# A change to a kernel

A Trainium2 kernel in raw Bass. Each change is traced through the code before it is run; then its result is given, and at the end why.

## The inputs

From the reference program:

~~~python
kernel_name = 'mk_sandwich_d1_jaxref_r4_190b6e'
_drawn_inputs = setup_inputs
def setup_inputs(seed: int=0):
    np.random.seed(seed)
    _w = jnp.asarray
    def _L0_attn_setup():
        import jax, jax.numpy as jnp
        import numpy as np
        H = 16
        def rotate_half(x):
            x1 = x[..., ::2]
            x2 = x[..., 1::2]
            return jnp.concatenate((-x2, x1), axis=-1)
        def rope_cache(n, hd):
            freqs = 10000.0 ** (-jnp.arange(0, hd, 2, dtype=jnp.float32) / hd)
            angles = jnp.arange(n, dtype=jnp.float32)[:, None] * freqs
            sin = jnp.sin(angles)
            cos = jnp.cos(angles)
            sin = jnp.stack([sin, sin], axis=-1).reshape(n, hd)
            cos = jnp.stack([cos, cos], axis=-1).reshape(n, hd)
            return (sin, cos)
        key = jax.random.key(seed)
        k1, k2, k3 = jax.random.split(key, 3)
        dim, inner = (256, 256)
        x = jax.random.normal(k1, (2, 512, dim), dtype=jnp.float32)
        w_qkv = jax.random.normal(k2, (dim, 3 * inner), dtype=jnp.float32) * dim ** (-0.5)
        w_out = jax.random.normal(k3, (inner, dim), dtype=jnp.float32) * inner ** (-0.5)
        b_out = jnp.zeros((dim,), dtype=jnp.float32)
        return {'x': x, 'w_qkv': w_qkv, 'w_out': w_out, 'b_out': b_out}
    _L0_attn_in = _L0_attn_setup()
    def _L0_ffn_setup():
        import jax, jax.numpy as jnp
        import numpy as np
        TOP_K = 2
        key = jax.random.key(seed)
        ks = jax.random.split(key, 7)
        B, L, D, H, E, S = (2, 512, 256, 128, 16, 512)
        s = lambda fan_in: (1.0 / np.sqrt(fan_in)).astype(np.float32)
        return {'x': jax.random.normal(ks[0], (B, L, D), jnp.float32), 'gate_w': jax.random.normal(ks[1], (E, D), jnp.float32) * s(D), 'w1': jax.random.normal(ks[2], (E, H, D), jnp.float32) * s(D), 'w2': jax.random.normal(ks[3], (E, D, H), jnp.float32) * s(H), 'sfc1': jax.random.normal(ks[4], (S, D), jnp.float32) * s(D), 'sfc2': jax.random.normal(ks[5], (S, D), jnp.float32) * s(D), 'sfc3': jax.random.normal(ks[6], (D, S), jnp.float32) * s(S)}
    _L0_ffn_in = _L0_ffn_setup()
    _d = {'L0_attn_x': _L0_attn_in['x'], 'L0_attn_w_qkv': _L0_attn_in['w_qkv'], 'L0_attn_w_out': _L0_attn_in['w_out'], 'L0_attn_b_out': _L0_attn_in['b_out'], 'L0_ffn_gate_w': _L0_ffn_in['gate_w'], 'L0_ffn_w1': _L0_ffn_in['w1'], 'L0_ffn_w2': _L0_ffn_in['w2'], 'L0_ffn_sfc1': _L0_ffn_in['sfc1'], 'L0_ffn_sfc2': _L0_ffn_in['sfc2'], 'L0_ffn_sfc3': _L0_ffn_in['sfc3']}
    _x0 = _d['L0_attn_x']
    _d['L0_attn_x'] = jax.random.normal(jax.random.fold_in(jax.random.key(seed), 1), (8, 512, 256), dtype=_x0.dtype)
    del _x0
    return _d
def setup_inputs(seed=0):
    import zlib
    import numpy as np
    out = dict(_drawn_inputs(seed))
    spreads = {'L0_attn_b_out': (0.0, 0.1)}
    factors = {}
    for name, (base, spread) in spreads.items():
        noise = np.random.default_rng([zlib.crc32(name.encode()), seed]).standard_normal(out[name].shape)
        drawn = base * np.exp(spread * noise) if base else spread * noise
        out[name] = jnp.asarray(drawn.astype(out[name].dtype))
    for name, factor in factors.items():
        out[name] = (out[name] * factor).astype(out[name].dtype)
    return out
~~~

## The kernel

This version passes the check below. Parts that the changes do not touch are left out, as marked.

~~~python
import math
import concourse.bass as bass
from concourse import mybir
from contextlib import ExitStack
B, N, D, H, HD = 8, 512, 256, 16, 16
P = 128
QT = N // P
DC = D // P
GH = 4
ROW = D + 2
PADS = 2 * B * N
NT = B * QT
E, HID = 16, 128
S = 512
SC = S // P
# ... lines 16 to 22 left out
CHUNKS = ALL // N + 2
# ... lines 24 to 28 left out
U32 = mybir.dt.uint32
# ... lines 30 to 33 left out
def attention(nc, ctx, x_in, w_qkv, cos_in, sin_in, ident_in, turns, rows_in, split, later_weights, X, O_rows, ident, pad,
              banks, held_parts, qk, v_first, halves, norm_parts, ahead):
    def sb(name, shape, dt=F32):
        return ctx.enter_context(nc.sbuf_tensor(name, shape, dt))
    def sem(name):
        return ctx.enter_context(nc.semaphore(name))
    w_hi, w_lo, xt_hi, xt_lo = held_parts
    stats, meanvar, vareps, rstd = norm_parts
    cos = sb("cos", [P, QT, HD])
    sin = sb("sin", [P, QT, HD])
# ... lines 44 to 50 stand in the diff
    xn = scratch[:, :].rearrange("p (t d) -> p t d", d=D)
    rope_a, rope_b = scratch[:, 0:2 * D], scratch[:, 2 * D:4 * D]
    v_aug = [v_first, sb("v_aug1", [P, QT, H, 2 * HD])]
    turned_hi = [sb(f"turned_hi{k}", [P, N], F32R) for k in "qk"]
    turned_lo = [sb(f"turned_lo{k}", [P, N], F32R) for k in "qk"]
    q_st = [sb(f"q_st{i}", [P, 4, N], F32R) for i in range(3)]
    k_st = [sb(f"k_st{i}", [P, 4, N], F32R) for i in range(3)]
    probs_all = sb("probs", [P, 4, 2, N])
    probs = [[probs_all[:, 2 * k + p, :, :] for p in range(2)] for k in range(2)]
    w_raw = probs_all[:, 0:2, :, :].rearrange("p a b n -> p (a b n)")[:, 0:DC * 3 * D].rearrange("p (c n) -> p c n", c=DC)
    turned = turns[0:4 * N, :].rearrange("(j k c p a) d -> j k c p (a d)", j=2, k=2, c=2, a=2)
    negmax = [sb(f"negmax{i}", [P, QT, GH]) for i in range(2)]
    parts = sb("parts", [P, 2, 2, 2, QT])
    part_r = sb("part_r", [P, QT, GH], F32R)
    max_rows = sb("max_rows", [GH * 2 * QT, P], F32R)
    turned_av, o_blocks = sb("turned_av", [P, N]), sb("o_blocks", [P, N // 32, 32])
    rden = sb("rden", [P, N // 32])
    score, ring, av, misc = banks[0], banks[1:3], banks[3], banks[4]
    DOUBLE = NGT * 8 - 14
# ... lines 70 to 77 stand in the diff
        sem(x) for x in "var_done rstd_done xn_done xt_ps xth_done xtl_done".split())
    qk_ps, qk_out, v_ps, v_done, rope_part, rope_part_v, rope_sum, qk_done = (
        sem(x) for x in "qk_ps qk_out v_ps v_done rope_part rope_part_v rope_sum qk_done".split())
    turn_ps, high_done, low_done, nat_ps, max_done, nm_hi, nm_done = (
        sem(x) for x in "turn_ps high_done low_done nat_ps max_done nm_hi nm_done".split())
    mt_ps, mt_done, sc_ps, exp_done, av_ps, av_read, rden_done, on_done, o_done = (
        sem(x) for x in "mt_ps mt_done sc_ps exp_done av_ps av_read rden_done on_done o_done".split())
    chunk_high, chunk_low = (sem(x) for x in "chunk_high chunk_low".split())
    chunk_in, chunk_out = ([sem(f"{x}{i}") for i in range(2)] for x in ("chunk_in", "chunk_out"))
    stored, placed = ([sem(f"{x}{k}") for k in "qk"] for x in ("stored", "placed"))
    max_placed = [sem(f"max_placed{i}") for i in range(2)]
    x_v = x_in.rearrange("b (t p) d -> p (b t) d", p=P)
    w_v = w_qkv.rearrange("(c p) n -> p c n", p=P)
    FIRST_CHUNK = 2
    FILLED_AT = (4, 8, 12, 16)
    chunk_at = lambda G: G - FIRST_CHUNK if 0 <= G - FIRST_CHUNK < CHUNKS else None
    LEAD = 14
    ROUNDS = [(G, r) for G in range(-5, NGT) for r in range(8)]
    TAIL = [(NGT, r) for r in range(4)]
    def natural_at(G, r):
        n = G * 8 + r + LEAD
        return (n // 8, n // 4 % 2, n % 4) if 0 <= n < NGT * 8 else None
    def av_at(G, r):
        if r % 2:
            return None
        Ga, kt = (G, r // 2 - 1) if r else (G - 1, QT - 1)
        return (Ga, kt) if 0 <= Ga < NGT else None
    places = [misc[:, :], av[:, :], score[:, 0, :], score[:, 1, :], *(ring[i][:, a, :] for i in range(2) for a in range(2))]
    AHEAD_OF_ROUNDS = [
# ... lines 107 to 113 stand in the diff
    STEADY = {(0, 1): ("v", 4, 0), (0, 5): ("turn", 4, 0), (0, 7): ("turn", 4, 1), (1, 1): ("v", 3, 1), (1, 5): ("xt", 7, 0),
              (1, 7): ("xt", 7, 1), (2, 1): ("turn", 2, 2), (2, 5): ("turn", 2, 3), (2, 7): ("qk", 6, 0), (3, 1): ("qk", 5, 1),
              (3, 5): ("qk", 5, 2), (3, 7): ("qk", 5, 3)}
    def misc_at(G, r):
        if r == 3:
            return ("m", G + 1, 0) if 0 <= G + 1 < NGT else None
        if (G % NG, r) not in STEADY:
            return None
        what, ahead, n = STEADY[G % NG, r]
        b = (G + ahead) // NG
        if not 1 <= b < B or b == 1 and what in ("xt", "qk"):
# ... lines 125 to 128 left out
    def number(Gn, p, t):
        return Gn * 8 + p * 4 + t
    def rope_products(engine, t, raw, a, b, done):
        heads = lambda x: x.rearrange("p (h d) -> p h d", d=HD)
        src = heads(raw)
        c = cos[:, t, :].unsqueeze(1).broadcast_to([P, 2 * H, HD])
        engine.tensor_tensor(heads(a), src, c, ALU.mult).then_inc(done, 1)
        for half in range(2):
# ... lines 137 to 158 stand in the diff
        sp.dma_start(ident[:, :], ident_in).then_inc(tables, 16)
        sp.dma_start(cos[:, :, :], cos_in.rearrange("(t p) d -> p t d", p=P)).then_inc(tables, 16)
        sp.dma_start(sin[:, :, :], sin_in.rearrange("(t p) d -> p t d", p=P)).then_inc(tables, 16)
        sp.dma_start(X[:, QT:2 * QT, :], x_v[:, QT:2 * QT, :]).then_inc(x_second, 16)
        experts_t, w_out, gate_t, b_out = later_weights
        split_v = split.rearrange("c p a k r -> c k p a r")
        def load_chunk(c):
            if c > 1:
                sp.wait_ge(chunk_out[c % 2], 32 * (c // 2))
            if c < CHUNKS - 2:
                sp.dma_start(chunk[c % 2], experts_t[:, c * N:(c + 1) * N]).then_inc(chunk_in[c % 2], 16)
            elif c == CHUNKS - 2:
                heads = w_out.rearrange("(a g d) f -> g a d f", a=2, d=HD)
                for g in range(GH):
                    sp.dma_start(chunk[c % 2][32 * g:32 * g + 32, :], heads[g]).then_inc(chunk_in[c % 2], 16)
            else:
                sp.dma_start(chunk[c % 2][:, 0:D], gate_t).then_inc(chunk_in[c % 2], 16)
                sp.dma_start(chunk[c % 2][:, D:2 * D], b_out[None, :].broadcast_to([P, D])).then_inc(chunk_in[c % 2], 16)
        def store_chunk(c):
            sp.wait_ge(chunk_low, c + 1)
            for k, src in enumerate((chunk_hi[c % 2].bitcast(F32), chunk[c % 2])):
                sp.dma_start(split_v[c, k], src.rearrange("p (a r) -> p a r", r=P)).then_inc(chunk_out[c % 2], 16)
        def store(J, kind):
            for part, (src, done) in enumerate(((turned_hi, high_done), (turned_lo, low_done))):
                sp.wait_ge(done, J * 2 + kind + 1)
                sp.dma_start(turned[J % 2, kind, part], src[kind][:, :].bitcast(F32)).then_inc(stored[kind], 16)
        def place_maxima(G):
            sp.wait_ge(mt_done, G + 1)
# ... lines 187 to 208 stand in the diff
            later = 1 <= b < B
            if turn == 1 and later:
                store(2 * b, 1)
            if turn == 2 and later:
                store(2 * b + 1, 0)
            if 0 <= G + 1 < NGT:
                place_maxima(G + 1)
            if G == -1:
                for b in range(5, B):
                    sp.dma_start(X[:, b * QT:(b + 1) * QT, :], x_v[:, b * QT:(b + 1) * QT, :]).then_inc(x_rest, 16)
            if turn == 1 and later:
                place(sp, 2 * b, 1)
            if turn == 3 and later:
                place(sp, 2 * b + 1, 1)
# ... lines 223 to 228 left out
            if G in FILLED_AT:
                n = E // len(FILLED_AT)
                at = E * REGION + FILLED_AT.index(G) * n * P
                sp.dma_start(rows_in[at:at + n * P, :].rearrange("(s p) d -> p s d", p=P),
                             pad[:, :].unsqueeze(1).broadcast_to([P, n, ROW])).then_inc(filled, 16)
            if turn == 0 and later:
                place(sp, 2 * b, 0)
            if turn == 2 and later:
                store(2 * b + 1, 1)
                place(sp, 2 * b + 1, 0)
            if G == NGT - 4:
                for i in range(2):
                    sp.wait_ge(chunk_out[i], 32 * (CHUNKS // 2))
                sp.wait_ge(v_ps, 2 * B)
                sp.wait_ge(turn_ps, 4 * B)
                sp.wait_ge(av_ps, (B - 1) * NG * QT)
                ahead["sync"](sp)
        sp.wait_ge(filled, 16 * len(FILLED_AT))
# ... lines 247 to 259 stand in the diff
                pool.wait_ge(xn_done, b * QT)
            nc.gpsimd.tensor_tensor(rstd[:, :], vareps[:, :], halves[:, :], ALU.pow).then_inc(rstd_done, 1)
        def rotated(b, t):
            n = b * QT + t
            pool.wait_ge(qk_out, copied(b, t))
            if n > 0:
                pool.wait_ge(qk_done, n)
            if b > 1 and t == 0:
# ... lines 268 to 271 left out
        def rope_add(b, t, elsewhere=len(FIRST_BY_VECTOR)):
            n = b * QT + t
            pool.wait_ge(rope_part, (n - elsewhere) * 3 + 3)
            nc.gpsimd.tensor_tensor(qk[b % 2][:, t, :], rope_a, rope_b, ALU.add).then_inc(qk_done, 1)
        def max_split(Gn):
            of_pairs = lambda x: x[:, :, :].rearrange("p t (r a) -> p t r a", a=2)
            maxima = of_pairs(negmax[Gn % 2])
            part = lambda c: parts[:, :, c, :, :].rearrange("p a r t -> p t r a")
            pool.wait_ge(max_done, Gn * 8 + 8)
            if Gn > 0:
                pool.wait_ge(mt_ps, Gn)
            nc.gpsimd.tensor_copy(of_pairs(part_r), maxima).then_inc(nm_hi, 1)
            pool.wait_ge(nm_hi, Gn + 1)
            nc.gpsimd.tensor_copy(part(0), of_pairs(part_r).bitcast(F32)).then_inc(nm_done, 1)
            nc.gpsimd.tensor_tensor(part(1), maxima, of_pairs(part_r).bitcast(F32), ALU.subtract).then_inc(nm_done, 1)
        def chunk_rest(c):
            pool.wait_ge(chunk_high, c + 1)
# ... lines 289 to 294 stand in the diff
        for t in range(QT):
            if t == QT - 1:
                max_split(0)
            rotated(1, t)
            rope_add(1, t)
        for G in range(NGT):
            b = (G + 6) // NG
            if G % NG == 3 and b < B:
# ... lines 303 to 320 left out
    def scalar_engine(act):
        def a_job(b, what, n, bank=misc):
# ... lines 323 to 325 left out
                    act.wait_ge(v_ps, b * 2)
                nc.scalar.copy(xt_hi[:, n, :], bank[:, :]).then_inc(xth_done, 1)
            if what == "qk":
                act.wait_ge(qk_ps, b * QT + n + 1)
                if b * QT + n > 1:
                    act.wait_ge(qk_done, b * QT + n - 1)
                nc.scalar.copy(qk_raw[n % 2][:, :], bank[:, :]).then_inc(qk_out, 1)
            if what == "v":
# ... lines 334 to 339 stand in the diff
            act.wait_ge(turn_ps, J * 2 + kind + 1)
            if J > 0:
                act.wait_ge(stored[kind], 32 * J)
            nc.scalar.copy(turned_hi[kind][:, :], bank[:, :]).then_inc(high_done, 1)
        def misc_job(what, Gm, p):
            if what == "turn":
                turned_high(Gm, p)
            elif what == "m":
# ... lines 348 to 351 left out
            else:
                a_job(Gm, what, p)
        def operand_done():
            act.wait_ge(v_ps, 2 * B)
            act.wait_ge(o_done, 2 * DC)
        act.wait_ge(w_loaded, 16)
        nc.scalar.copy(w_hi[:, :, :], w_raw[:, :, :]).then_inc(w_hi_done, 1)
        act.wait_ge(ones_v, 1)
# ... lines 360 to 366 stand in the diff
        for G, r in ROUNDS:
            if G >= 0:
                R = G * 8 + r
                before = G * QT + r // 2 - 1
                if before > 0:
                    act.wait_ge(av_ps, before)
                for a in range(2):
                    act.wait_ge(sc_ps, R * 2 + a + 1)
                    nc.scalar.activation(probs[r // 2 % 2][r % 2][:, a, :], score_of(R)[:, a, :], ACT.Exp,
                                         scale=HD ** -0.5).then_inc(exp_done, 1)
            if misc_at(G, r):
                misc_job(*misc_at(G, r))
            if (G, r) == (-1, 3):
                what, b, n, place_of = AHEAD_OF_ROUNDS[-1]
                a_job(b, what, n, places[place_of])
            if r == 4 and chunk_at(G - 1) is not None:
                c = chunk_at(G - 1)
                act.wait_ge(chunk_in[c % 2], 16 * (c // 2 + 1 + (0, 3, 1)[max(c - CHUNKS + 3, 0)]))
                nc.scalar.copy(chunk_hi[c % 2], chunk[c % 2]).then_inc(chunk_high, 1)
            ahead["scalar"](act, G, r, operand_done)
    def vector_engine(dve):
# ... lines 388 to 397 left out
        def norm_apply(b, t):
            if t == 0:
                dve.wait_ge(rstd_done, b + 1)
                if b > 0:
                    dve.wait_ge(qk_done, b * QT)
                if b > 0:
                    dve.wait_ge(xt_ps, b * DC)
            nc.vector.tensor_scalar(xn[:, t, :], X[:, b * QT + t, :], meanvar[:, t, 0:1], rstd[:, t:t + 1],
                                    ALU.subtract, ALU.mult).then_inc(xn_done, 1)
# ... lines 407 to 410 left out
        def turned_low(J, kind, bank=misc):
            dve.wait_ge(high_done, J * 2 + kind + 1)
            nc.vector.tensor_tensor(turned_lo[kind][:, :], bank[:, :], turned_hi[kind][:, :].bitcast(F32),
                                    ALU.subtract).then_inc(low_done, 1)
        def row_max(Gn, p, t):
            dve.wait_ge(nat_ps, number(Gn, p, t) + 1)
            if t == 0 and p == 0 and Gn > 1:
                dve.wait_ge(nm_done, (Gn - 1) * 2)
            nc.vector.tensor_reduce(negmax[Gn % 2][:, t, 2 * p:2 * p + 2], ring[t % 2][:, :, :], AX.X, ALU.max,
                                    negate=True).then_inc(max_done, 1)
        def turn_values(Gn):
            dve.wait_ge(av_ps, Gn * QT + QT)
            if Gn > 0:
                dve.wait_ge(on_done, Gn)
            nc.vector.transpose(turned_av[:, :], av[:, :]).then_inc(av_read, 1)
            dve.wait_ge(av_read, Gn + 1)
            nc.vector.reciprocal(rden[:, :], turned_av[:, HD::2 * HD]).then_inc(rden_done, 1)
        def normalise(Gn):
            half = Gn % 2
            dve.wait_ge(rden_done, Gn + 1)
            if Gn > 1 and half == 0:
                dve.wait_ge(o_done, Gn // 2)
            nc.vector.tensor_tensor(
                o_blocks[:, :, half * HD:(half + 1) * HD],
                turned_av[:, :].rearrange("p (q j) -> p q j", j=2 * HD)[:, :, 0:HD],
                rden[:, :].unsqueeze(2).broadcast_to([P, N // 32, HD]), ALU.mult).then_inc(on_done, 1)
        def turn_back(Gn):
            b, c = Gn // NG, Gn % NG // 2
            dve.wait_ge(on_done, Gn + 1)
# ... lines 440 to 454 stand in the diff
        for t in range(QT):
            norm_stats(1, t)
        norm_aggregate(1)
        dve.wait_ge(tables, 48)
        for i, t in enumerate(FIRST_BY_VECTOR):
            dve.wait_ge(qk_ps, t + 1)
            if i > 1:
                dve.wait_ge(rope_sum, i - 1)
            pa, pb = (probs[1][i % 2][:, k, :] for k in range(2))
            rope_products(nc.vector, t, places[2 + t], pa, pb, rope_part_v)
            dve.wait_ge(rope_part_v, i * 3 + 3)
            nc.vector.tensor_tensor(qk[0][:, t, :], pa, pb, ALU.add).then_inc(rope_sum, 1)
# ... lines 467 to 469 left out
        for t in range(QT):
            norm_apply(1, t)
        for what, J, n, place_of in AHEAD_OF_ROUNDS[DC:]:
            if what == "xt":
                xt_low(J, n, places[place_of])
            if what == "turn":
                turned_low(J, n, places[place_of])
        for G, r in ROUNDS + TAIL:
# ... lines 478 to 490 left out
            if norm_at(G) == 2 and r == 0:
                dve.wait_ge(x_third, 16 * 3)
            if norm_at(G) == 5 and r == 0:
                dve.wait_ge(x_rest, 16 * (B - 5))
# ... lines 495 to 498 left out
            if norm_at(G) is not None and r == 7:
                for t in range(QT):
                    norm_apply(norm_at(G), t)
            ahead["vector"](dve, G, r)
    def tensor_engine(pe):
        def a_job(b, what, n, bank=misc):
# ... lines 505 to 511 left out
            if what == "qk":
                if n == 0:
                    pe.wait_ge(xtl_done, b * DC + DC)
                tiles, cols, width = [n], slice(0, 2 * D), 2 * D
            else:
                tiles, cols, width = [2 * n, 2 * n + 1], slice(2 * D, 3 * D), D
            terms = [(k, t, c, x, w) for k, t in enumerate(tiles) for c in range(DC)
                     for x, w in ((xt_lo, w_hi), (xt_hi, w_lo), (xt_hi, w_hi))]
            for j, (k, t, c, x, w) in enumerate(terms):
                last = nc.tensor.matmul(bank[:, k * width:(k + 1) * width], x[:, c, t * P:(t + 1) * P], w[:, c, cols],
                                        start=j == 0, stop=j == len(terms) - 1, skip_group_check=True)
            last.then_inc(qk_ps if what == "qk" else v_ps, 1)
        def misc_free(job):
            if job not in MISC_BEFORE:
                pe.wait_ge(qk_out, copied(1, 2))
                return
            what, Gm, n = MISC_BEFORE[job]
            if what == "turn":
                pe.wait_ge(low_done, Gm * 2 + n + 1)
            elif what == "m":
                pe.wait_ge(mt_done, Gm + 1)
            elif what == "xt":
                pe.wait_ge(xtl_done, Gm * DC + n + 1)
            elif what == "qk":
# ... lines 536 to 538 left out
        def turn_job(J, kind, bank=misc):
            b, half = J // 2, J % 2
            pe.wait_ge(qk_done, b * QT + QT)
            for t in range(QT):
                last = nc.tensor.transpose(bank[:, t * P:(t + 1) * P], qk[b % 2][:, t, (2 * kind + half) * P:(2 * kind + half + 1) * P],
                                           ident[:, :])
            last.then_inc(turn_ps, 1)
        def misc_job(job):
            what, Gm, p = job
            misc_free(job)
            if what == "turn":
                turn_job(Gm, p)
            elif what == "m":
                pe.wait_ge(nm_done, Gm * 2 + 2)
                nc.tensor.transpose(misc[0:GH * 2 * QT, 0:P], parts[:, :, :, :, :].rearrange("p a c r t -> p (a c r t)"),
                                    ident[:, :]).then_inc(mt_ps, 1)
            else:
                a_job(Gm, what, p)
# ... lines 557 to 563 stand in the diff
                pe.wait_ge(low_done, 4)
            q, k = operands(Gn, p)
            half = ring[t % 2]
            for a in range(2):
                rows = slice(64 * a, 64 * a + 48)
                last = nc.tensor.matmul(half[:, a, :], q[rows, t * P:(t + 1) * P], k[rows, :],
                                        start=True, stop=True)
            last.then_inc(nat_ps, 1)
        def scores(G, p, kt, a):
# ... lines 573 to 577 left out
            elif R > DOUBLE:
                pe.wait_ge(exp_done, R * 2 - 3 + a)
            elif R > 0:
                pe.wait_ge(exp_done, R * 2 - 1 + a)
            elif a == 0:
                pe.wait_ge(qk_out, copied(1, 1))
            q, k = operands(G, p)
            rows = slice(64 * a, 64 * a + 64)
            nc.tensor.matmul(score_of(R)[:, a, :], k[rows, kt * P:(kt + 1) * P], q[rows, :], start=True, stop=True).then_inc(sc_ps, 1)
        def attend(G, kt):
# ... lines 588 to 590 left out
                pe.wait_ge(v_done, b * 2 + 1)
                if G == 0:
                    pe.wait_ge(qk_out, copied(1, 3))
                if G > 0:
                    pe.wait_ge(av_read, G)
            if kt == QT // 2:
                pe.wait_ge(v_done, b * 2 + 2)
            for i in range(GH):
# ... lines 599 to 604 stand in the diff
        def job_ahead(what, b, n, place_of):
            if what == "qk" and b == 0 and n == 0:
                pe.wait_ge(w_split, 1)
            if what == "xt" and b == 1:
                pe.wait_ge(v_done, n + 1)
            if what == "turn":
# ... lines 611 to 618 stand in the diff
            if natural_at(G, r):
                natural_scores(*natural_at(G, r))
            if 0 <= G < NGT:
                scores(G, r % 2, r // 2, 1)
            if av_at(G, r):
# ... lines 624 to 631 stand in the diff
def run_block(nc, sync=None, gpsimd=None, scalar=None, vector=None, tensor=None):
    with nc.Block() as block:
        if sync:
            block.sync(sync)
        if gpsimd:
            block.gpsimd(gpsimd)
        if scalar:
            block.scalar(scalar)
# ... lines 640 to 643 left out
def products(nc, out_ap, pieces, first=True, last=True):
    n = 3 * len(pieces)
    terms = [pair for st, mv in pieces for pair in ((st[1], mv[0]), (st[0], mv[1]), (st[0], mv[0]))]
    for k, (a, b) in enumerate(terms):
# ... lines 648 to 653 left out
def feed_forward(nc, ctx, iota_in, upper_in, split, rows_in, rows_out, out, X, O_rows, ident, pad, before):
    def sb(name, shape, dt=F32):
        return ctx.enter_context(nc.sbuf_tensor(name, shape, dt))
    def sem(name):
        return ctx.enter_context(nc.semaphore(name))
# ... lines 659 to 662 left out
    turned_o = [sb(f"{x}1", [P, DC, N], F32R) for x in ("t_hi", "t_lo")]
    halves = sb("halves", [P, QT])
# ... lines 665 to 668 left out
    base, power, result = (sb("row_" + x, [P, 2, QT]) for x in ("base", "power", "result"))
    with ExitStack() as for_attention:
        qk = [for_attention.enter_context(nc.sbuf_tensor(f"qk{i}", [P, QT, 2 * D], F32)) for i in range(2)]
        v_first = for_attention.enter_context(nc.sbuf_tensor("v_aug0", [P, QT, H, 2 * HD], F32))
    shared = sb("shared", [P, (ALL - S1) // P, 2, P], F32R)
    wide_bank = lambda name: ctx.enter_context(nc.psum_tensor(name, [P, 2, N], F32))
    banks = [wide_bank("scores"), wide_bank("ring0"), wide_bank("ring1")]
    banks += [ctx.enter_context(nc.psum_tensor(x, [P, N], F32)) for x in ("av", "misc")]
    pairs = projected[:, :, :, :].rearrange("p k c n -> p (k c n)")
    upper_r, ones_r, ident_r = (pairs[:, 4 * N + i * P:4 * N + (i + 1) * P] for i in range(3))
    small = pairs[:, 0:2 * N * 2].rearrange("p (a k r) -> p a k r", k=2, r=P)
# ... lines 680 to 682 left out
    split_v = split.rearrange("c p a k r -> p c a k r")
# ... lines 684 to 688 left out
    asem = lambda name: sem("a_" + name)
    tr_s, hi_s, lo_s, a_s, g_s, silu_s, h_s, hh_s, hl_s, y_s, kept_s = (
        sem("shared_" + x) for x in "tr hi lo a g silu h hh hl y kept".split())
    sums_s, ag_s, var_s, pow_s, nmr_s, z_s, held = (sem("norm_" + x) for x in "sums ag var pow nmr z held".split())
    ROWS = [0, 2, 4, 6, 7, 1, 3, 5]
    EARLY = 5
    small_in, shared_in, consts_in, consts, masks, set_s = (asem(x) for x in "small_in shared_in consts_in consts masks set".split())
    oh_s, ol_s, proj_s, z1_s, x2_s, xt_s, xh_s, xl_s = (
        asem(x) for x in "oh ol proj z1 x2 xt xh xl".split())
    gate_s, lt_s, lg_s, gap_s, ratio_s, taken_s, route_s, both_s, wts_s, rank_s, slot_s = (
        asem(x) for x in "gate lt lg gap ratio taken route both wts rank slot".split())
    first_rows, copied, scattered = ([asem(f"{x}{i}") for i in range(2)] for x in ("first_rows", "copied", "scattered"))
    total_s, summed_s, table_s, end_s, inverse_s, counts_s, turned_s, zeroed, weights_in = (
        asem(x) for x in "total summed table end inverse counts turned zeroed weights_in".split())
    WO, GW, BIAS = 0, DC * D, DC * D + DC * P
    LAST = B + 1
    def ring_jobs():
# ... lines 706 to 708 left out
        return [job for job in order if live(job[1])] + [("total", 0, 0), ("turn", 0, 0)]
    RING = {job: n for n, job in enumerate(ring_jobs())}
    RING_AT = ring_jobs()
    ring_of = lambda job: ring[RING[job] % 2]
# ... lines 713 to 719 left out
    def operand_free(engine, b):
        if b == B - 1:
            engine.wait_ge(proj_s, 2 * B)
        else:
            if b > 1:
                engine.wait_ge(gate_s, b - 1)
            if b % 2 == 0 and b > 0:
                engine.wait_ge(g_s, b // 2 * SC)
    def ring_free(pe, job):
        n = RING[job]
        if n < 2:
            return
        kind, b, c = RING_AT[n - 2]
        if kind == "xt":
            pe.wait_ge(xl_s, b * DC + c + 1)
        elif kind == "gate":
            pe.wait_ge(lt_s, b + 1)
        elif kind == "l":
            pe.wait_ge(taken_s, b + 1)
        elif kind == "rank":
# ... lines 740 to 749 left out
    def project(pe, s, both=(0, 1)):
# ... lines 751 to 755 left out
        for k in both:
            if s > 0:
                pe.wait_ge(z1_s, s * QT - 2 + 2 * k)
            for t in (2 * k, 2 * k + 1):
                cols = slice(t * P, (t + 1) * P)
                out_ap = bank_y[k][:, t % 2 * D:(t % 2 + 1) * D]
                for j, bias in enumerate(part(small, BIAS, D)):
# ... lines 763 to 771 left out
    def powers(pool, s):
# ... lines 773 to 781 left out
        nc.gpsimd.tensor_tensor(result[:, lo:hi, :], base[:, lo:hi, :], power[:, lo:hi, :], ALU.pow).then_inc(ratio_s, 1)
# ... lines 783 to 835 left out
    def second_statistics(dve, s):
# ... lines 837 to 839 left out
        statistics(dve, s, 1, lambda t: X[:, s * QT + t, :], base[:, 0, :])
# ... lines 841 to 846 left out
    def ahead_sync(sp):
        sp.dma_start(small.rearrange("p (c a) k r -> p c a k r", a=SC).bitcast(F32), split_v[:, CHUNKS - 2:CHUNKS]).then_inc(small_in, 16)
        sp.dma_start(whole_of(shared), split_v[:, S1 // N:CHUNKS - 2]).then_inc(shared_in, 16)
    def ahead_constants():
        nc.gpsimd.memset(halves[:, :], -0.5)
        nc.gpsimd.memset(base[:, :, :], math.e)
# ... lines 853 to 883 left out
    before(banks, [projected[:, 0, :, :], projected[:, 1, :, :], *turned_o], qk, v_first, halves,
# ... lines 885 to 889 left out
    first_loaded = [sem(f"loaded{i}") for i in range(2)]
    first_tiles = pairs[:, 0:2 * 2 * ROW].bitcast(F32).rearrange("p (i f d) -> p i f d", f=2, d=ROW)
    with ExitStack() as sub:
        sbt = lambda name, shape, dt=F32: sub.enter_context(nc.sbuf_tensor("a_" + name, shape, dt))
        upper = sbt("upper", [P, P])[:, :]
        iota = sbt("iota", [P, E])
        places = sbt("places", [P, NT + 1])
        spare = experts[:, (W2 + E * D - 2 * N) // P:(W2 + E * D) // P, :, :].rearrange("p a k r -> p (a k r)").rearrange("p (k c n) -> p k c n", k=2, c=DC)
        t_hi = [sbt("t_hi0", [P, DC, N], F32R), turned_o[0], spare[:, 0, :, :]]
        t_lo = [sbt("t_lo0", [P, DC, N], F32R), turned_o[1], spare[:, 1, :, :]]
        silu, h_hi, h_lo = ([sbt(f"{x}{i}", [P, N], dt) for i in range(2)] for x, dt in (("silu", F32), ("h_hi", F32R), ("h_lo", F32R)))
        lt = sbt("lt", [E, N])
        top, topi, ids = sbt("top", [P, QT, 8]), sbt("topi", [P, QT, 8], U32), sbt("ids", [P, QT, 2])
        den = sbt("den", [P, QT])
        extra = sbt("extra", [P, NT, 2])
        second_rows = [sbt(f"second_rows{i}", [P, 2, ROW]) for i in range(2)]
# ... lines 906 to 908 left out
        slots_i = sbt("slots_i", [P, NT, 2], U32)
# ... lines 910 to 915 left out
        def sync(sp):
            sp.dma_start(upper, upper_in).then_inc(consts_in, 16)
            sp.dma_start(iota[:, :], iota_in).then_inc(consts_in, 16)
            whole = whole_of(experts)
            for b in range(B):
# ... lines 921 to 925 left out
                if b == 0:
                    sp.wait_ge(consts, 3)
                for i in range(2):
# ... lines 929 to 932 left out
                    sp.dma_start(second_rows[i][:, :, D:ROW], extra[:, t:t + 2, :]).then_inc(copied[i], 16)
# ... lines 934 to 936 left out
            for e in range(E):
                at = sp.snap(at_r[e], min_val=e * REGION, max_val=(e + 1) * REGION - P)
                sp.dma_start(rows_in[bass.ds(at, P), :], pad[:, :]).then_inc(zeroed, 16)
# ... lines 940 to 954 left out
        def gpsimd(pool):
            nc.gpsimd.iota(O_rows[:, :, D + 1:ROW].bitcast(U32), pattern=[[P, NT], [0, 1]], base=0, channel_multiplier=1).then_inc(consts, 1)
            nc.gpsimd.iota(extra[:, :, 1:2].bitcast(U32), pattern=[[P, NT], [0, 1]], base=NT * P, channel_multiplier=1).then_inc(consts, 1)
            nc.gpsimd.iota(numbers[:, 0:NT], pattern=[[P, NT]], base=0, channel_multiplier=0)
            nc.gpsimd.iota(numbers[:, NT:NT + 1], pattern=[[0, 1]], base=0, channel_multiplier=1).then_inc(consts, 1)
            pool.wait_ge(consts, 3)
# ... lines 961 to 1039 left out
        def vector(dve):
# ... lines 1041 to 1060 left out
            def choices(b):
# ... lines 1062 to 1064 left out
                nc.vector.tensor_tensor(hot[b % 2][:, :, :], iota[:, :].unsqueeze(1).broadcast_to([P, 2 * QT, E]),
                                        ids[:, :, :].rearrange("p t k -> p (t k)").unsqueeze(2).broadcast_to([P, 2 * QT, E]),
# ... lines 1067 to 1088 left out
            def slot_rows(b):
# ... lines 1090 to 1093 left out
                nc.vector.tensor_tensor(chosen[:, :, :].rearrange("p (t k) e -> p t k e", k=2),
                                        hot[b % 2][:, :, :].rearrange("p (t k) e -> p t k e", k=2),
                                        rank.unsqueeze(2).broadcast_to([P, QT, 2, E]), ALU.mult).then_inc(table_s, 1)
# ... lines 1097 to 1106 left out
            def counts():
                dve.wait_ge(total_s, 1)
                after(nc.vector.tensor_copy(total[:, :], ring_of(("total", 0, 0))[:, 0:E]))
                nc.vector.scalar_tensor_tensor(counts_i[:, :], iota[0:1, :], float(REGION), total[0:1, :], ALU.mult, ALU.add).then_inc(counts_s, 1)
            def ends():
                after(nc.vector.tensor_tensor(wide[:, :, :], total[:, :].unsqueeze(2).broadcast_to([P, E, NT]),
                                              places[:, 0:NT].unsqueeze(1).broadcast_to([P, E, NT]), ALU.is_gt))
                after(nc.vector.tensor_reduce(needed[:, :], wide[:, :, :], AX.X, ALU.add))
                after(nc.vector.tensor_copy(end[0][:, :], needed[:, :]))
                for i, shift in enumerate((1, 2, 4, 8)):
# ... lines 1117 to 1119 left out
            def owners():
                step = places[:, NT:NT + 1]
                after(nc.vector.tensor_scalar(delta[:, :], needed[:, :], float(-P), float(REGION), ALU.mult, ALU.add))
                after(nc.vector.tensor_tensor(passed[:, 0, :], step.broadcast_to([P, E]), end[0][:, :], ALU.is_ge))
# ... lines 1124 to 1127 left out
            def tables():
# ... lines 1129 to 1131 left out
            dve.wait_ge(consts, 3)
            nc.vector.tensor_copy(places[:, :], numbers[:, :]).then_inc(set_s, 1)
# ... lines 1134 to 1168 left out
            tables()
# ... lines 1170 to 1255 left out
    with ExitStack() as sub:
        sbt = lambda name, shape, dt=F32: sub.enter_context(nc.sbuf_tensor("m_" + name, shape, dt))
        msem = lambda name: sub.enter_context(nc.semaphore("m_" + name))
        PAIRS = TILES // 2
        LOADS, HELD = 9, 4
        loaded = first_loaded + [msem(f"loaded{i}") for i in range(len(first_loaded), LOADS)]
        sent = [msem(f"sent{i}") for i in range(LOADS)]
        xt_s, xhi_s, xlo_s, mh_s, pre_s, msilu_s, gt_s, ghi_s, glo_s, my_s, scaled_s = (
            msem(x) for x in "xt xhi xlo h pre silu gt ghi glo y scaled".split())
        x_out, added, pair_s, whole_s, res_s, last_out, shifted = (msem(x) for x in "x_out added pair whole res last_out shifted".split())
        two = lambda name, shape, dt=F32: [sbt(f"{name}{i}", shape, dt) for i in range(2)]
        early_rows = pairs[:, 0:5 * 2 * ROW].bitcast(F32).rearrange("p (i f d) -> p i f d", f=2, d=ROW)
        rows = [early_rows[:, i, :, :] for i in range(5)] + [sbt(f"rows{i}", [P, 2, ROW])[:, :, :] for i in range(5, LOADS)]
        y = [sbt(f"y{i}", [P, 2, D]) for i in range(HELD)]
        h_hi, h_lo = two("h_hi", [P, N], F32R), two("h_lo", [P, N], F32R)
# ... lines 1271 to 1275 left out
        silu = [g_all[:, :, :, :].rearrange("p i f r -> p (i f r)"), sbt("silu", [P, N])]
# ... lines 1277 to 1284 left out
        moe_v = rows_out[0:PADS, :].rearrange("(k b t p) d -> k b p t d", k=2, b=B, p=P)
# ... lines 1286 to 1289 left out
        NORM_AT = {M0 + q: j for j, q in enumerate((3, 4, 5, 6, 7, 8, 9))}
# ... lines 1291 to 1296 left out
        def all_sent(engine):
            for i in range(LOADS):
                engine.wait_ge(sent[i], sends(i))
        def sync(sp):
            AT = 16
            at_r = [sp.alloc_register(name=f"row_at{j}") for j in range(AT)]
            for s in range(PAIRS):
# ... lines 1304 to 1307 left out
                for f in range(2 if s >= len(first_loaded) else 0):
                    at = sp.snap(at_r[(2 * s + f) % AT], min_val=0, max_val=RECORDS - P)
                    sp.dma_start(rows[s % LOADS][:, f, :], rows_in[bass.ds(at, P), :]).then_inc(loaded[s % LOADS], 16)
# ... lines 1311 to 1314 left out
            for j, b in enumerate(ROWS):
# ... lines 1316 to 1324 left out
        def gpsimd(pool):
# ... lines 1326 to 1336 left out
            for s in range(PAIRS):
                for f in range(2):
                    pool.wait_ge(scaled_s, 2 * s + f + 1)
                    nc.gpsimd.indirect_dma_start(
                        out=rows_out, out_offset=bass.IndirectOffsetOnAxis(ap=rows[s % LOADS][:, f, D + 1:ROW].bitcast(U32), axis=0),
                        in_=y[s % HELD][:, f, :], in_offset=None, bounds_check=PADS - 1, oob_is_err=False).then_inc(sent[s % LOADS], 16)
# ... lines 1343 to 1353 left out
        def scalar(act):
# ... lines 1355 to 1378 left out
            for s in STEPS:
# ... lines 1380 to 1393 left out
                if of(o):
# ... lines 1395 to 1397 left out
                    for f in range(2):
                        nc.scalar.activation(y[o % HELD][:, f, :], bank_o[o % 2][:, f, :], ACT.Copy,
                                             scale=rows[o % LOADS][:, f, D:D + 1]).then_inc(scaled_s, 1)
# ... lines 1401 to 1503 left out
        def tensor(pe):
# ... lines 1505 to 1526 left out
            def second(m):
# ... lines 1528 to 1531 left out
                elif n == 0:
# ... lines 1533 to 1538 left out
            for s in STEPS:
# ... lines 1540 to 1543 left out
                if of(x):
# ... lines 1545 to 1547 left out
                    for f in range(2):
                        for c in range(DC):
                            last = nc.tensor.transpose(bank_x[x % 2][:, f, c, :], rows[x % LOADS][:, f, c * P:(c + 1) * P], ident[:, :])
# ... lines 1551 to 1558 left out
                if of(s):
# ... lines 1560 to 1562 left out
                    for f in range(2):
                        at = expert_of(2 * s + f)
                        terms = [(x_part, c) for c in range(DC) for x_part in (x_lo, x_hi)]
                        for k, (x_part, c) in enumerate(terms):
# ... lines 1567 to 1572 left out
                if of(o):
# ... lines 1574 to 1576 left out
                    for f in range(2):
                        at = expert_of(2 * o + f)
                        for k, (a, w) in enumerate(((g_lo, 0), (g_hi, 1), (g_hi, 0))):
# ... lines 1580 to 1592 left out
def transformer_layer(nc, x, w_qkv, w_out, b_out, gate_t, experts_t, cos, sin, ident_in, iota,
                      upper, steps, rows128, rows_in, rows_out, out):
    with ExitStack() as ctx:
        X = ctx.enter_context(nc.sbuf_tensor("X", [P, NT, D], F32))
        O_rows = ctx.enter_context(nc.sbuf_tensor("O", [P, NT, ROW], F32))
        pad = ctx.enter_context(nc.sbuf_tensor("pad", [P, ROW], F32))
        ident = ctx.enter_context(nc.sbuf_tensor("identity", [P, P], F32))
        records = nc.dram_tensor("records", (RECORDS, ROW), F32, kind="Internal").ap()
        split = nc.dram_tensor("split", (CHUNKS, P, SC, 2, P), F32, kind="Internal").ap()
        def before(banks, held_parts, qk, v_first, halves, norm_parts, ahead):
            with ExitStack() as sub:
                sync, gpsimd, scalar, vector, tensor = attention(
                    nc, sub, x, w_qkv, cos, sin, ident_in, rows_in, records, split, (experts_t, w_out, gate_t, b_out), X, O_rows,
                    ident, pad, banks, held_parts, qk, v_first, halves, norm_parts, ahead)
                run_block(nc, sync, gpsimd, scalar, vector, tensor)
        with ExitStack() as sub:
            feed_forward(nc, sub, iota, upper, split, records, rows_out, out, X, O_rows, ident, pad, before)
def kernel(L0_attn_x, L0_attn_w_qkv, L0_attn_w_out, L0_attn_b_out, L0_ffn_gate_w, L0_ffn_w1, L0_ffn_w2,
# ... lines 1611 to 1614 left out
    def rows(a):
# ... lines 1616 to 1621 left out
    freqs = np.float32(10000.0) ** (-np.arange(0, HD, 2, dtype=np.float32) / np.float32(HD))
    angles = np.arange(N, dtype=np.float32)[:, None] * freqs
    sin = np.repeat(np.sin(angles), 2, axis=1).astype(np.float32)
    sin[:, 0:HD // 2] *= -1
    inputs = {
        "x": np.asarray(L0_attn_x),
        "w_qkv": np.asarray(L0_attn_w_qkv),
        "w_out": rows(L0_attn_w_out),
        "b_out": np.asarray(L0_attn_b_out),
        "gate_t": rows(gate),
        "experts_t": np.concatenate([
            w1.reshape(E, HID, DC, P).transpose(3, 0, 2, 1).reshape(P, -1),
            w2.transpose(2, 0, 1).reshape(P, -1),
            rows(np.asarray(L0_ffn_sfc1).T), rows(np.asarray(L0_ffn_sfc2).T), rows(np.asarray(L0_ffn_sfc3).T)], axis=1),
# ... lines 1636 to 1641 left out
        "iota": np.tile(np.arange(E, dtype=np.float32), (P, 1)),
    }
    nc = bacc.Bacc("TRN2", target_bir_lowering=False, num_devices=1)
    aps = {k: nc.dram_tensor("in_" + k, a.shape, mybir.dt.from_np(a.dtype), kind="ExternalInput").ap()
           for k, a in inputs.items()}
    out = nc.dram_tensor("out", (B, N, D), F32, kind="ExternalOutput").ap()
    rows_in, rows_out = (nc.dram_tensor(name, (TILES * P, D), F32, kind="Internal").ap() for name in ("rows_in", "rows_out"))
# ... lines 1649 to 1651 left out
~~~

## The check

Each version is built for the chip and then run in the instruction-level simulator with its race detector on. The run must end, and the outputs must be finite and agree with the reference within bounds. A version can fail by a data race, a semaphore race, a deadlock, NaN or inf, wrong values, a read of memory that it has not written, or a refusal by the build. The simulator fills memory that was never written with NaN and refuses most reads of bytes that still belong to an earlier tile. The race detector takes semaphore waits and drains, with what follows from them, as order. Queue order serves between TensorE's matmuls and transposes, except in the row-tile case below; on another engine it does not order a compute instruction's write after an earlier compute instruction's read, whatever the distance. It also counts as data races, when nothing orders them, two engines on one PSUM bank and 32-partition quadrant, reads included; two matmuls from different row tiles of one tiling mode into one bank and quadrant; and two Pool instructions in which different Q7 cores both read or both write the same 16 partitions, the cores being counted from each operand's start partition. A wait on an engine's compute instruction covers its earlier compute instructions. Most reads of SBUF or PSUM bytes last written under another tensor's name are refused, padding included.

## Change 1, to the kernel above

~~~diff
--- before.py
+++ after.py
@@ -44,7 +44,6 @@
     late = O_rows[:, NT - 4:NT, :].rearrange("p t d -> p (t d)")
     chunk = [sb("chunk", [P, N])[:, :], late[:, 0:N]]
     chunk_hi = [sb("chunk_hi", [P, N], F32R)[:, :], late[:, N:2 * N].bitcast(F32R)]
-    one_rows, zero_rows = chunk[0][0:HD, :], chunk_hi[0][0:HD, :].bitcast(F32)
     O = O_rows[:, :, 0:D]
     qk_raw = [sb(f"qk_raw{i}", [P, 2 * D]) for i in range(2)]
     scratch = sb("scratch", [P, QT * D])
@@ -70,8 +69,8 @@
     def score_of(R):
         return ring[0] if R > DOUBLE and R % 2 else score
     held = sem("held")
-    filled, x_first, x_second, x_third, x_rest, w_loaded, tables = (
-        sem(x) for x in "filled x_first x_second x_third x_rest w_loaded tables".split())
+    first_rows_set, filled, x_first, x_second, x_third, x_rest, w_loaded, tables = (
+        sem(x) for x in "first_rows_set filled x_first x_second x_third x_rest w_loaded tables".split())
     w_hi_done, w_split, consts, rows_set, ones_v, stats_done, aggr_done = (
         sem(x) for x in "w_hi_done w_split consts rows_set ones_v stats_done aggr_done".split())
     var_done, rstd_done, xn_done, xt_ps, xth_done, xtl_done = (
@@ -107,7 +106,6 @@
         ("xt", 0, 0, 0), ("xt", 0, 1, 1), ("qk", 0, 0, 2), ("qk", 0, 1, 3), ("qk", 0, 2, 4), ("qk", 0, 3, 5), ("v", 0, 0, 0), ("v", 0, 1, 1),
         ("turn", 0, 0, 6), ("turn", 0, 1, 7), ("xt", 1, 0, 0), ("xt", 1, 1, 1), ("turn", 1, 0, 4), ("turn", 1, 1, 5),
         ("qk", 1, 0, 2), ("qk", 1, 1, 3), ("qk", 1, 2, 0), ("qk", 1, 3, 1)]
-    LAST_AHEAD = (-2, 3)
     FIRST_BY_VECTOR = (1, 2, 3)
     def copied(b, t):
         return b * QT + t + 1 - len(FIRST_BY_VECTOR) * min(b, 1)
@@ -137,22 +135,26 @@
             cols = slice(8 * half, 8 * half + 8)
             engine.tensor_tensor(heads(b)[:, :, cols], src[:, :, 1 - half::2],
                                  sin[:, t, cols].unsqueeze(1).broadcast_to([P, 2 * H, 8]), ALU.mult).then_inc(done, 1)
-    def wait_placed(engine, J, kind):
-        engine.wait_ge(placed[kind], 16 * 6 * (J + 1))
+    def wait_placed(engine, J, kind, half=1):
+        engine.wait_ge(placed[kind], 16 * 6 * (J + 2 if J or half else 1))
     def operands(G, p):
         return (st[G // 2 % 3][:, G % 2 * 2 + p, :] for st in (q_st, k_st))
     def norm_at(G):
         b = (G + 8) // NG
         return b if G % NG == 0 and 2 <= b < B else None
-    def place(engine, J, kind):
+    def place(engine, J, kind, of_heads=slice(0, 4)):
         engine.wait_ge(stored[kind], 32 * (J + 1))
-        if J >= 3:
+        if J == 0:
+            engine.wait_ge(first_rows_set, 2)
+        elif J < 3:
+            engine.wait_ge(rows_set, 2 * J)
+        else:
             engine.wait_ge(sc_ps, (J - 3) * 32 + 32)
         st = (q_st, k_st)[kind][J % 3]
         for off, part in ((0, 0), (16, 1 - kind), (32, kind)):
             heads = turned[J % 2, kind, part].rearrange("(h a d) n -> a d h n", a=2, d=HD)
             for a in range(2):
-                engine.dma_start(st[64 * a + off:64 * a + off + HD, :, :].bitcast(F32), heads[a]).then_inc(placed[kind], 16)
+                engine.dma_start(st[64 * a + off:64 * a + off + HD, of_heads, :].bitcast(F32), heads[a][:, of_heads, :]).then_inc(placed[kind], 16)
     def sync_engine(sp):
         sp.dma_start(X[:, 0:QT, :], x_v[:, 0:QT, :]).then_inc(x_first, 16)
         sp.dma_start(w_raw[:, :, :], w_v).then_inc(w_loaded, 16)
@@ -187,22 +189,17 @@
             for a in range(2):
                 sp.dma_start(q_st[G // 2 % 3][64 * a + 48:64 * a + 50, G % 2 * 2:G % 2 * 2 + 2, :].bitcast(F32),
                              max_rows[4 * QT * a:4 * QT * (a + 1), :].bitcast(F32)).then_inc(max_placed[G % 2], 16)
-        sp.wait_ge(consts, 1)
-        for i in range(3):
-            for st, rows in ((q_st, zero_rows), (k_st, one_rows)):
-                for a in range(2):
-                    sp.dma_start(st[i][64 * a + 48:64 * a + 64, :, :].bitcast(F32),
-                                 rows.unsqueeze(1).broadcast_to([HD, 4, N])).then_inc(rows_set, 16)
-        sp.wait_ge(rows_set, 16 * 12)
         for b in range(2, 5):
             sp.dma_start(X[:, b * QT:(b + 1) * QT, :], x_v[:, b * QT:(b + 1) * QT, :]).then_inc(x_third, 16)
         for kind in range(2):
             store(0, kind)
-        place(sp, 0, 0)
+        for half in range(2):
+            place(sp, 0, 0, slice(2 * half, 2 * half + 2))
+        wait_placed(sp, 0, 1, 0)
+        place(sp, 0, 1, slice(2, 4))
         for kind in range(2):
             store(1, kind)
         place(sp, 1, 0)
-        wait_placed(sp, 0, 1)
         place(sp, 1, 1)
         for G in range(-1, NGT):
             turn, b = G % NG, (G + NG) // NG
@@ -247,13 +244,12 @@
     def gpsimd_engine(pool):
         ahead["constants"]()
         nc.gpsimd.memset(pad[:, 0:D + 1], 0.0)
-        nc.gpsimd.iota(pad[:, D + 1:ROW].bitcast(U32), pattern=[[0, 1]], base=PADS, channel_multiplier=1)
-        nc.gpsimd.memset(zero_rows, 0.0)
-        nc.gpsimd.memset(one_rows, 1.0).then_inc(consts, 1)
-        for i in range(2):
-            last = nc.gpsimd.memset(v_aug[i][:, :, :, :], 1.0)
-        last.then_inc(ones_v, 1)
-        pool.wait_ge(ones_v, 1)
+        nc.gpsimd.iota(pad[:, D + 1:ROW].bitcast(U32), pattern=[[0, 1]], base=PADS, channel_multiplier=1).then_inc(consts, 1)
+        nc.gpsimd.memset(v_aug[0][:, :, :, :], 1.0).then_inc(ones_v, 1)
+        def constant_rows(i):
+            nc.gpsimd.memset(q_st[i][:, :, :].bitcast(F32), 0.0).then_inc(rows_set, 1)
+            nc.gpsimd.memset(k_st[i][:, :, :].bitcast(F32), 1.0).then_inc(rows_set, 1)
+        constant_rows(1)
         def row_scale(b):
             pool.wait_ge(var_done, b + 1)
             if b > 0:
@@ -289,6 +285,8 @@
             nc.gpsimd.tensor_tensor(chunk[c % 2], chunk[c % 2], chunk_hi[c % 2].bitcast(F32), ALU.subtract).then_inc(chunk_low, 1)
         pool.wait_ge(tables, 48)
         row_scale(0)
+        constant_rows(2)
+        nc.gpsimd.memset(v_aug[1][:, :, :, :], 1.0).then_inc(ones_v, 1)
         rotated(0, 0)
         rope_add(0, 0, 0)
         row_scale(1)
@@ -334,6 +332,8 @@
                 act.wait_ge(v_ps, b * 2 + n + 1)
                 if b > 1 and n == 0:
                     act.wait_ge(av_ps, (b - 1) * NG * QT)
+                if b == 1 and n == 0:
+                    act.wait_ge(ones_v, 2)
                 nc.scalar.copy(v_aug[b % 2][:, 2 * n:2 * n + 2, :, 0:HD].rearrange("p t h d -> p (t h) d"),
                                bank[:, :].rearrange("p (h d) -> p h d", d=HD)).then_inc(v_done, 1)
         def turned_high(J, kind, bank=misc):
@@ -360,7 +360,7 @@
         for what, b, n, place_of in AHEAD_OF_ROUNDS[:-1]:
             if what == "turn":
                 if (b, n) == (1, 0):
-                    place(act, 0, 1)
+                    place(act, 0, 1, slice(0, 2))
                 turned_high(b, n, places[place_of])
             elif what != "qk" or b > 0 or n not in FIRST_BY_VECTOR:
                 a_job(b, what, n, places[place_of])
@@ -440,15 +440,17 @@
             if Gn == NGT - NG + 1:
                 dve.wait_ge(chunk_out[1], 32 * (CHUNKS // 2))
             nc.vector.transpose(turned_rows(O, b, c), o_blocks[:, :, :].rearrange("p (a q) j -> p a (q j)", a=2)).then_inc(o_done, 1)
+        nc.vector.memset(q_st[0][:, :, :].bitcast(F32), 0.0).then_inc(first_rows_set, 1)
+        nc.vector.memset(k_st[0][:, :, :].bitcast(F32), 1.0).then_inc(first_rows_set, 1)
         dve.wait_ge(x_first, 16)
         for t in range(QT):
             norm_stats(0, t)
         norm_aggregate(0)
+        for t in range(QT):
+            norm_apply(0, t)
         dve.wait_ge(w_hi_done, 1)
         nc.vector.tensor_tensor(w_lo[:, :, :], w_raw[:, :, :], w_hi[:, :, :].bitcast(F32),
                                 ALU.subtract).then_inc(w_split, 1)
-        for t in range(QT):
-            norm_apply(0, t)
         for c in range(DC):
             xt_low(0, c, places[c])
         dve.wait_ge(x_second, 16)
@@ -557,7 +559,7 @@
         def natural_scores(Gn, p, t):
             if t == 0:
                 for kind in range(2):
-                    wait_placed(pe, Gn // 2, kind)
+                    wait_placed(pe, Gn // 2, kind, Gn % 2)
             if number(Gn, p, t) > 1:
                 pe.wait_ge(max_done, number(Gn, p, t) - 1)
             elif number(Gn, p, t) == 0:
@@ -599,6 +601,11 @@
                 last = nc.tensor.matmul(av[32 * i:32 * i + 32, :], v_aug[b % 2][:, kt, g * GH + i, :],
                                         probs[kt % 2][i // 2][:, i % 2, :], start=kt == 0, stop=kt == QT - 1)
             last.then_inc(av_ps, 1)
+        def keep_awake(times):
+            for _ in range(times):
+                nc.tensor.matmul(places[7][:, 0:D], pad[:, 0:P], pad[:, 0:D], start=True, stop=True)
+        pe.wait_ge(consts, 1)
+        keep_awake(12)
         pe.wait_ge(w_hi_done, 1)
         pe.wait_ge(tables, 48)
         pe.wait_ge(xn_done, QT)
@@ -611,8 +618,10 @@
                 turn_job(b, n, places[place_of])
             else:
                 a_job(b, what, n, places[place_of])
-        for job in AHEAD_OF_ROUNDS[:-1]:
+        for i, job in enumerate(AHEAD_OF_ROUNDS):
             job_ahead(*job)
+            if i == DC - 1:
+                keep_awake(4)
         for G, r in ROUNDS:
             if 0 <= G < NGT:
                 scores(G, r % 2, r // 2, 0)
@@ -624,8 +633,6 @@
                 attend(*av_at(G, r))
             if misc_at(G, r):
                 misc_job(misc_at(G, r))
-            if (G, r) == LAST_AHEAD:
-                job_ahead(*AHEAD_OF_ROUNDS[-1])
             ahead["tensor"](pe, G, r, lambda: pe.wait_ge(max_done, NGT * 8))
         attend(NGT - 1, QT - 1)
     return sync_engine, gpsimd_engine, scalar_engine, vector_engine, tensor_engine
~~~

### Trace

**Step 1. The diff, hunk by hunk.**
- `one_rows, zero_rows` go. They were views of `chunk[0]` and `chunk_hi[0]`.
- A new semaphore, `first_rows_set`, appears.
- `LAST_AHEAD` goes.
- `wait_placed` gains `half`. `place` gains `of_heads` and waits on `first_rows_set` or `rows_set`.
- SP loses its `consts` wait, the twelve constant-row DMAs and the `rows_set` wait. J=0 is placed in two halves per kind.
- Pool: `consts` moves onto the pad iota, `v_aug[0]` alone gives `ones_v` 1, and `pool.wait_ge(ones_v, 1)` is removed. `constant_rows(1)` and `constant_rows(2)` fill whole `q_st`/`k_st` tiles, and `v_aug[1]` is filled later.
- ACT: a wait for `ones_v` 2 appears, and the placing of J=0 kind 1 covers heads 0:2.
- DVE: memsets of `q_st[0]` and `k_st[0]` come first, and `norm_apply(0)` moves ahead of `w_lo`.
- PE: `wait_placed` passes `Gn % 2`, `keep_awake` writes `places[7]`, and the last ahead-job moves before the rounds.

**Step 2. Counts on `placed`.** One `place` call issues 3×2 = 6 DMAs, or 96. Kind 0, J=0: two SP calls reach 192. Kind 1, J=0: ACT 96 plus SP 96 reach 192. J=1 reaches 288 and J=2 reaches 384. `16 * 6 * (J + 2 if J or half else 1)` gives 96 for J=0 half 0, 192 for half 1, 288 for J=1, and 96·9 = 864 for J=7. The formula agrees.

Are the heads right? `operands(0, p)` takes indices 0 and 1, `slice(0, 2)`; G=1 takes 2 and 3. They match.

**Step 3. Can other increments meet `placed` 96?** For kind 1, SP executes `wait_placed(sp, 0, 1, 0)` before its own half, so only ACT's six DMAs reach 96. For kind 0, SP issues both halves with no wait on `placed[0]` between them, and PE waits for 96. The skill page on DMA warns that two DMAs in flight sharing a semaphore can fill each other's count, so silicon is exposed here.

The version that passed let `place(sp, 1, 0)` follow `place(sp, 0, 0)` on the same queue, with PE waiting for 96. The only conditions between were `stored`, `high_done` and `low_done`, none of which implies that `placed[0]` had arrived. That earlier pass is evidence that the checker orders increments of one queue on one semaphore. This remains a hardware doubt and a small checker risk.

**Step 4. Constant rows.** Who writes rows 48:64 and 112:128 before `scores` reads 64 rows? `constant_rows(1)` gives `rows_set` 2 and `constant_rows(2)` gives 4. `place` J=1 waits for 2, J=2 for 4, and J=0 for `first_rows_set` 2. The DMAs therefore follow the whole-tile fills, and PE's wait on `placed` inherits them. `place_maxima(0)` on SP follows `place(sp, 0, 0)`, so the zero fill cannot land over the maxima. Both fills are fp32 views with SBUF outputs, which DVE and Pool may write. Values 0 and 1 are unchanged, and each tile has its own name.

**Step 5. `v_aug`.** ACT waits for `ones_v` 1 before its first b=0 copy. The first b=1 copy is G=0, r=1, `("v", 4, 0)`, with (0+4)//4 = 1 and n=0; it now waits for 2. n=1 follows on the same queue. PE reads after `v_done`. Ordered.

**Step 6. `pad`.** PE waits `consts` 1, raised by the iota; a wait covers the earlier memset too. SP's fill DMAs at G=4 lost the `consts` wait, but `place(sp, 1, 0)` waited for `rows_set` 2, which Pool raises after writing `pad`. Covered.

**Step 7. `keep_awake`.** `places[7]` is `ring[1][:, 1, :]`. The output is [128, 256] fp32, 1 KiB, inside one bank. Four more run after job 1, and `("turn", 0, 1, 7)` later overwrites the bank from the same engine. DVE's early reads use `places[3]` to `places[5]`. No reader meets these results, and the full array is one row tile.

**Step 8. Last ahead-job.** `("qk", 1, 3, 1)` writes `av`. Its previous content was `("xt", 1, 1, 1)`; at `qk` b=1, n=0, PE waited `xtl_done` 4, so both readers are finished. ACT's read stays at (-1, 3). `attend` for G=0 waits `qk_out` ≥ `copied(1, 3)` = 4+3+1−3 = 5, after that read. Ordered.

**Step 9. Cycles.** SP stores J=0, places kind 0, then waits for ACT's half. ACT needs `stored[1]` 32 and `first_rows_set` 2, both produced without that SP wait. SP's `store(1, …)` needs later ACT work, which ACT reaches. DVE's `norm_apply(0)` needs `rstd_done`, which Pool gives after `var_done` and `tables`; neither needs `w_lo`. No cycle in the printed lines.

**Step 10. The removed `pool.wait_ge(ones_v, 1)`.** What did it order? It covered every earlier Pool instruction, including `nc.gpsimd.memset(halves[:, :], -0.5)` inside `ahead["constants"]()`. The next Pool use is `row_scale(0)`: `nc.gpsimd.tensor_tensor(rstd[:, :], vareps[:, :], halves[:, :], ALU.pow)`. That reads the bytes the memset wrote.

Which waits stand between now? `pool.wait_ge(tables, 48)` and `pool.wait_ge(var_done, 1)`. `tables` comes from three SP DMAs issued before SP waits on Pool at all. `var_done` comes from DVE after its two memsets, `x_first`, and the statistics of X; in the printed lines DVE has taken nothing from Pool. `consts` goes to PE, `ones_v` to ACT, and `rows_set` to SP's later `place`; none of those feeds the first `var_done`. No chain leads from the `halves` memset back to Pool.

**Step 11. Does queue order or distance close it?** Between writer and reader are the pad memset and iota, `v_aug[0]`, and two 2048-element fills. Core k writes and reads the same 16 partitions, and the skill page on GPSIMD says a core starts the next instruction after its own share, so hardware would probably deliver −0.5. The detector, however, counts waits and drains as order and among compute instructions grants queue order only to TensorE. The code's habit agrees: `max_split` puts `pool.wait_ge(nm_hi, Gn + 1)` between a Pool copy and its Pool reader, and `rope_add` waits `rope_part`.

Lines 853 to 883 and the end of `norm_aggregate` are left out; a wait there could close this, but none is printed.

**Step 12. Weighing.** Placement counts, constant rows, `v_aug`, `pad`, the wake-up matmuls and the moved job all close. The shared `placed[0]` count is a lesser risk. The `halves` write followed by `row_scale(0)`'s read has lost its only printed order, on every schedule and near the start of the kernel. The forecast is a data race reported there; the main doubt is whether the detector excuses a distant read on the same Pool cores, or an unseen wait exists.

Verdict before the run: it fails with a data race (chance of passing: 42 in 100).

### Result

The version failed with a data race.

~~~text
RaceCondition: Single-core race (core 0)
READ(halves) without proper synchronization with prior op WRITE(halves) which is Pool instruction #5, but this READ is only synchronized with Pool instructions through #4.
Prior Instruction I-689 :  PL Memset out=[dt.float32@halves_set:[[4, 128], [1, 4]]] mode=Const constant=3204448256 
Current Instruction I-699 :  PL TensorTensor wait:S[var_done]>=1 out=[dt.float32@row_rstd_set:[[4, 128], [1, 4]]] in=[dt.float32@row_vareps_set:[[4, 128], [1, 4]], dt.float32@halves_set:[[4, 128], [1, 4]]] op=AluOpType.pow  update:S[rstd_done]++1
~~~

## Trying a fix

Steps 10 and 11 found it: the memset of `halves` is Pool instruction #5, and the `pow` in `row_scale(0)`, which waits only for `var_done` 1, is synchronized with Pool through #4. `pool.wait_ge(ones_v, 1)` must return, just before that reader.

~~~diff
--- before.py
+++ after.py
@@ -285,4 +285,5 @@
             nc.gpsimd.tensor_tensor(chunk[c % 2], chunk[c % 2], chunk_hi[c % 2].bitcast(F32), ALU.subtract).then_inc(chunk_low, 1)
         pool.wait_ge(tables, 48)
+        pool.wait_ge(ones_v, 1)
         row_scale(0)
         constant_rows(2)
~~~

The `v_aug[0]` memset raises `ones_v` to 1 after the `halves` memset, so the wait covers it and the other constants. It stands before the second increment and needs nothing from another engine, so it adds no cycle and no count changes. The doubt left is a second fault that the early stop hid, chiefly the two halves sharing `placed[0]`, though the passing kernel queued `place(sp, 1, 0)` behind a wait for 96 in the same way. Chance of passing: 80 in 100.

The patched version failed with a semaphore race.

~~~text
SemaphoreRace: PE (I-4183) waits for semaphore $212 placedq >= 96, which can be met by SP (I-71) (incremented it to 16), SP (I-72) (incremented it to 32), SP (I-73) (incremented it to 48), SP (I-74) (incremented it to 64), SP (I-75) (incremented it to 80), SP (I-76) (incremented it to 96) and also by SP (I-79) (incremented it to 112), SP (I-80) (incremented it to 128), SP (I-81) (incremented it to 144), SP (I-82) (incremented it to 160), SP (I-83) (incremented it to 176), SP (I-84) (incremented it to 192): on hardware the wait may pass after either.
~~~

### A second try, on top of the first

The first fault is gone: the `halves` race is not reported, and a fault that it hid now shows, the one step 3 called a lesser risk. Each `place(sp, 0, 0, …)` issues six DMAs of 16. The first call, I-71 to I-76, brings `placedq` to 96; the second, I-79 to I-84, brings it to 192. The change split the call in a loop with no wait on `placed[0]` between, and let PE wait for 96. That increment set is ordered neither after PE's wait nor after the six it counted, so PE may read heads 0:2 before they have landed. SP has to see 96 before it issues the second half, as `wait_placed(sp, 0, 1, 0)` already does for kind 1. In the passing kernel the stores of J=1, whose completion `place(sp, 1, 0)` awaits, stood between on SP's queue.

~~~diff
--- before.py
+++ after.py
@@ -194,6 +194,7 @@
         for kind in range(2):
             store(0, kind)
-        for half in range(2):
-            place(sp, 0, 0, slice(2 * half, 2 * half + 2))
+        place(sp, 0, 0, slice(0, 2))
+        wait_placed(sp, 0, 0, 0)
+        place(sp, 0, 0, slice(2, 4))
         wait_placed(sp, 0, 1, 0)
         place(sp, 0, 1, slice(2, 4))
~~~

SP's wait for 96 counts exactly the six DMAs it has issued, so the next six increments follow those that PE counts. Those DMAs need nothing further from SP, so no cycle arises, and totals stay at 192. The increments of J=1 still come behind stores of J=1 that follow the second halves on SP's queue, for both kinds. The remaining risk is another hidden fault, such as in the moved last job. Chance of passing: 82 in 100.

The patched version passed the check.

The pass confirms both waits together, though neither run tested the second alone and the patched version was not run on a chip. They cure both faults; the overlap of kind 0's two first placements is given up. The first try's "waits only for `var_done` 1" holds for `row_scale(0)` itself; Pool waits for `tables` 48 before it, which does not cover the memset either. Its "must return" is too strong, since `consts` 1 also follows the memset. Its "in the same way" is false: stores stood between. The second try's "the one step 3 called a lesser risk" misplaces the words: they are step 12's, and step 3 wrote "a small checker risk".

## Why change 1 failed

The check takes waits and drains as order, and among compute instructions plain queue order serves only between TensorE's matmuls and transposes, except in the row-tile case. A wait on an engine's compute instruction covers its earlier compute instructions, so the start-up wait named for `v_aug` also protected `halves`. What supplies #4 is not printed.

The second fault has another rule. For a wait for at least a count, an increment that it did not count is safe when ordered after the wait, or after the increments that it counted. Issuing two `place` calls on one queue gives neither, because a DMA's packets may be spread over engines that nothing orders. Before the change, J=1's kind 0 placements first awaited `stored[0]` at 64, which stores queued behind J=0's placements had to supply.

Chip harm from the `halves` read is unclear. Both operands cover 128 partitions with the same layout, so each core reads what it wrote. In the Trainium skill, the page "GPSIMD Engine Reference" reports stale reads across cores, which is another case. For the shared count, its page "DMA: Bandwidth & Descriptors" warns that a later DMA's early completions can fill an earlier one's wait.

The trace in hindsight. The forecast was right about the first fault. Step 10 decided it, and both of step 12's doubts are settled: distance did not excuse the read, and no unseen wait covered it.

Step 3 saw the second fault and weighed it too low. It is false where it says of `stored`, `high_done` and `low_done` "none of which implies that `placed[0]` had arrived", and its inference that "the checker orders increments of one queue on one semaphore" was refuted by the second run. The stores of J=1 came after the placements on SP's queue, and their completion was awaited; the two halves have nothing of the kind between them. Step 12's "Placement counts" do not all close.

Step 11 is false where it lists "Between writer and reader are the pad memset and iota, `v_aug[0]`, and two 2048-element fills": `nc.gpsimd.memset(base[:, :, :], math.e)` is printed right after the `halves` memset. Its "would probably deliver −0.5" is a guess.

Step 7's "DVE's early reads use `places[3]` to `places[5]`" is incomplete: `xt_low(0, c, places[c])` also takes `places[0]` and `places[1]`. The loop over `AHEAD_OF_ROUNDS[DC:]` also takes `places[6]` and `places[7]`, but `places[7]` only after `("turn", 0, 1, 7)` has overwritten the bank, so step 7's conclusion stands.

To carry over. When a wait on an engine's own start-up fill is removed, list every earlier access on that engine that it also covered, and find another order for each later access that conflicts with one of them, on that same engine too. A wait named for one buffer, as `ones_v` here, may be the only order for another, as `halves`. When one batch of DMAs is split in two on one semaphore and a reader waits for the first part's count, order the second part's increments after the reader's wait or after the first part's increments. A wait for that count before issuing the second part does this. Giving the parts separate semaphores, or letting the reader wait for the full count, also removes the race.
